# A change to a kernel

A Trainium2 kernel in raw Bass. Each change is traced through the code before it is run; then its result is given, and at the end why.

## The inputs

From the reference program:

~~~python
kernel_name = 'mk_seq_postln_d2_jaxref_r8_9fad40'
~~~

The reference program's inputs, by name, type and shape:

~~~text
L0_attn_x: float32 [32, 256, 128]
L0_attn_Wq: float32 [128, 128]
L0_attn_Wk: float32 [128, 128]
L0_attn_Wv: float32 [128, 128]
L0_attn_Wp: float32 [128, 128]
L0_attn_bp: float32 [128]
L0_attn_rel_embed: float32 [256, 128]
L0_ffn_router_w: float32 [128, 14]
L0_ffn_rms_w: float32 [14, 128]
L0_ffn_w1: float32 [14, 128, 256]
L0_ffn_w2: float32 [14, 256, 128]
L0_ffn_rms_w_s: float32 [2, 128]
L0_ffn_w1_s: float32 [2, 128, 256]
L0_ffn_w2_s: float32 [2, 256, 128]
L1_attn_ln1_g: float32 [128]
L1_attn_ln1_b: float32 [128]
L1_attn_Wk: float32 [128, 128]
L1_attn_Wv: float32 [128, 128]
L1_attn_Wr: float32 [128, 128]
L1_attn_Wo: float32 [128, 128]
L1_attn_time_decay: float32 [128]
L1_attn_time_first: float32 [128]
L1_attn_mix_k: float32 [128]
L1_attn_mix_v: float32 [128]
L1_attn_mix_r: float32 [128]
L1_attn_ln2_g: float32 [128]
L1_attn_ln2_b: float32 [128]
L1_attn_Wfk: float32 [128, 512]
L1_attn_Wfv: float32 [512, 128]
L1_attn_Wfr: float32 [128, 128]
L1_ffn_ln1_w: float32 [128]
L1_ffn_ln1_b: float32 [128]
L1_ffn_in_proj_w: float32 [384, 128]
L1_ffn_in_proj_b: float32 [384]
L1_ffn_out_proj_w: float32 [128, 128]
L1_ffn_out_proj_b: float32 [128]
L1_ffn_ln2_w: float32 [128]
L1_ffn_ln2_b: float32 [128]
L1_ffn_router_w: float32 [8, 128]
L1_ffn_w1: float32 [8, 128, 256]
L1_ffn_w2: float32 [8, 256, 128]
~~~

## The kernel

This version passes the check below. Parts that the changes do not touch are left out, as marked.

~~~python
from contextlib import ExitStack
import concourse.bass as bass
from concourse import mybir
ALU = mybir.AluOpType
ACT = mybir.ActivationFunctionType
AX = mybir.AxisListType
F32 = mybir.dt.float32
BF16 = mybir.dt.bfloat16
I32 = mybir.dt.int32
P = 128
B, T, D = 32, 256, 128
TOK = B * T
BLK = T // P
NPG = P // B
NT = TOK // P
NH, HD = 16, 8
# ... lines 17 to 24 left out
def scope(nc, ctx, tag):
    def sb(name, shape, dt=F32):
        return ctx.enter_context(nc.sbuf_tensor(f"{tag}_{name}", shape, dt))
    def psum(name):
        return ctx.enter_context(nc.psum_tensor(f"{tag}_{name}", [P, 512], F32))
# ... lines 30 to 48 left out
    return sb, psum, sem
class Core:
    def __init__(self, nc, ctx, a):
# ... lines 52 to 54 left out
        self.ident = sb("ident", [P, P])
# ... lines 56 to 64 left out
        self.vector_passed, self.pool_passed, self.sync_passed = (
            ctx.enter_context(nc.semaphore(x)) for x in ("vector_passed", "pool_passed", "sync_passed"))
# ... lines 67 to 72 left out
def setup(nc, c):
    with ExitStack() as ctx:
        sb, psum, sem = scope(nc, ctx, "setup")
# ... lines 76 to 79 left out
        def _(pool):
            nc.gpsimd.memset(c.ident[:, :], 0.0).then_inc(filled, 1)
# ... lines 82 to 95 left out
class Heads:
    SLOTS, AHEAD, RAWS, MV, STORES = 3, 9, 3, 32, 4
    def __init__(self, nc, ctx):
        sb, psum, sem = scope(nc, ctx, "heads")
# ... lines 100 to 131 left out
def project_heads(nc, c, heads):
# ... lines 133 to 135 left out
    with ExitStack() as ctx:
        sb, psum, sem = scope(nc, ctx, "project")
# ... lines 138 to 216 left out
        def _(act):
# ... lines 218 to 229 left out
            for i in range(PARTS // 2):
                for u in range(2):
                    for j in range(PART):
# ... lines 233 to 235 left out
                        nc.scalar.copy(qk[j][:, :], qk_bank[j % 2][:, :]).then_inc(qk_out, 1)
# ... lines 237 to 256 left out
def wait_past(eng, sem, value):
    if not isinstance(value, int) or value > 0:
        eng.wait_ge(sem, value)
def attend_relative(nc, c, heads_in):
# ... lines 261 to 266 left out
    LAG, RING = 4, 8
# ... lines 268 to 273 left out
    with ExitStack() as ctx:
        sb, psum, sem = scope(nc, ctx, "attend")
# ... lines 276 to 285 left out
        s_bank, t_bank, o_bank = [psum(f"score_bank{j}") for j in range(3)], [psum(f"turn_bank{j}") for j in range(2)], psum("out_bank")
        consts_in, x_in = sem("consts_in"), sem("x_in")
        qk_made, summed, first_centred, centred, turned, exped, pv_done = (
            sem(n) for n in ("qk_made", "summed", "first_centred", "centred", "turned", "exped", "pv_done"))
# ... lines 290 to 341 left out
        def _(pe):
# ... lines 343 to 367 left out
            def bank_free(t, what):
                at = order.index(what)
                if t == 0:
                    wait_past(pe, exped, what - LAG)
# ... lines 372 to 380 left out
                if isinstance(before, int):
                    wait_past(pe, exped, NH * now + before - LAG + 1)
                else:
                    pe.wait_ge(drained, extra_no(now, before))
            def turn(t, h):
                bank_free(t, h)
                n = NH * t + h - LAG
                pe.wait_ge(first_centred, n + 1)
                pe.wait_ge(centred, n + 1)
                bank = bank_of(h)
                for j in range(3):
                    mm = nc.tensor.transpose(bank[:, j * P:(j + 1) * P], score[:, (h - LAG) % RING, j * P:(j + 1) * P], c.ident[:, :])
                mm.then_inc(turned, 1)
            def extra(t, what):
                bank_free(t, what)
                bank = bank_of(what)
                if what == "heads":
                    pe.wait_ge(drained, extra_no(t, "outs1"))
                    for j in range(BLK):
                        mm = nc.tensor.transpose(bank[:, j * P:(j + 1) * P], heads[:, j, :, :].rearrange("p h d -> p (h d)"),
                                                 c.ident[:, :])
# ... lines 402 to 407 left out
                else:
                    half = int(what[-1])
                    pe.wait_ge(outs_ready, 2 * (t - 1) + half + 1)
                    for k in range(FOLD * BLK):
                        q, j = k // BLK, k % BLK
                        mm = nc.tensor.transpose(bank[:, k * P:(k + 1) * P], outs[:, FOLD * half + q, j * P:(j + 1) * P], c.ident[:, :])
                mm.then_inc(extra_made, 1)
            def mix(t, s, v):
# ... lines 416 to 424 left out
                for g in range(QUAD):
                    m = QUAD * quad + g
                    nc.tensor.matmul(o_bank[MV * g:MV * (g + 1), lo:lo + T], now[:, 0, m, :], prob_t[:, m % RING, 0:T],
                                     start=True, stop=False)
                for g in range(QUAD):
                    m = QUAD * quad + g
                    mm = nc.tensor.matmul(o_bank[MV * g:MV * (g + 1), lo + P:lo + T], now[:, 1, m, :], prob_t[:, m % RING, T:W],
                                          start=False, stop=True)
                mm.then_inc(pv_done, 1)
            def batch(t):
                v = t % 3
                first, last = t == 0, t == B
                for s in range(STEPS):
# ... lines 438 to 446 left out
                    if not (first and h < LAG) and not (last and h >= LAG):
                        turn(t, h)
                        turn(t, h + 1)
# ... lines 450 to 457 left out
        def _(act):
            def move_relative(no, ring, half):
                act.wait_ge(rel_made, no + 1)
                nc.scalar.copy(raw[:, ring, 2 * half:2 * half + 2, :], r_bank[:, :, 0:W]).then_inc(rel_moved, 1)
            def exponents(t, h):
                n = NH * t + h - LAG
                act.wait_ge(turned, n + 1)
                wait_past(act, pv_done, NQ * t + h // QUAD - 1 - 1)
                nc.scalar.activation(prob_t[:, (h - LAG) % RING, :], bank_of(h)[:, 0:W], ACT.Exp).then_inc(exped, 1)
            def centre(t, h):
                act.wait_ge(summed, NH * t + h + 1)
                nc.scalar.activation(score[:, h % RING, 0:P], score[:, h % RING, 0:P], ACT.Identity,
                                     bias=extreme[:, h % RING, 0:1], scale=-1.0).then_inc(first_centred, 1)
            def outputs_out(t, half):
# ... lines 472 to 474 left out
                nc.scalar.copy(outs[:, 2 * half:2 * half + 2, :].rearrange("p q t -> p (q t)"), o_bank[:, :]
                               ).then_inc(outs_ready, 1)
            def batch(t):
                first, last = t == 0, t == B
                for s in range(STEPS):
# ... lines 480 to 492 left out
                    if not (first and h < LAG) and not (last and h >= LAG):
# ... lines 494 to 500 left out
        def _(dve):
            def sum_scores(t, h, v):
# ... lines 503 to 505 left out
                wait_past(dve, turned, n - RING + 1)
                bank, row = s_bank[(v + h) % 3], h % RING
                nc.vector.tensor_tensor_reduce(
                    score[:, row, 0:P], bank[:, 0:P], rel[:, quad, h % QUAD, 0:P],
                    -SM_SCALE, 3.0e38, ALU.add, ALU.min, extreme[:, row, 0:1])
                nc.vector.tensor_tensor_reduce(
                    score[:, row, P:W], bank[:, P:W], rel[:, quad, h % QUAD, P:W],
                    SM_SCALE, -3.0e38, ALU.add, ALU.max, extreme[:, row, 1:2]).then_inc(summed, 1)
            def centre(t, h):
                dve.wait_ge(summed, NH * t + h + 1)
                nc.vector.tensor_scalar(score[:, h % RING, P:W], score[:, h % RING, P:W], extreme[:, h % RING, 1:2], None,
# ... lines 517 to 589 left out
        def _(pool):
            def take_values(t, v):
                wait_past(pool, pv_done, NQ * (t - 2))
                for k in range(BLK):
                    copy = nc.gpsimd.tensor_copy(v_now[v][:, k, :, 0:HD + 1], values[:, BLK * t + k, :, :])
                copy.then_inc(v_ready, 1)
# ... lines 596 to 625 left out
TOPK = 2
# ... lines 627 to 631 left out
GROUPS, TAKEN, LOADED = 2, 8, 4
# ... lines 633 to 635 left out
NPAIR = PAIRED * (PAIRED - 1) // 2
PAIR_STEPS = (TOK + NPAIR * (P - 1)) // P
ROW = 2 * D + 2
NOWHERE = 65536.0
FETCHED, HELD = 16, 24
# ... lines 641 to 651 left out
class Choice:
    def __init__(self, nc, ctx, name):
        self.slots = ctx.enter_context(nc.sbuf_tensor(f"{name}_slots", [P, NT * TOPK], I32))
        self.gates = ctx.enter_context(nc.sbuf_tensor(f"{name}_gates", [P, NT, TOPK], F32))
class Experts:
# ... lines 657 to 664 left out
    def prepare_choice(self, nc, ctx, choice):
# ... lines 666 to 668 left out
        self.slots, self.gates = choice.slots, choice.gates
# ... lines 670 to 674 left out
class Pairs:
    def __init__(self, nc, ctx):
        sb = lambda what, shape, dt=F32: ctx.enter_context(nc.sbuf_tensor(f"pair_{what}", shape, dt))
        self.take, self.put = sb("take", [P, PAIR_STEPS], I32), sb("put", [P, PAIR_STEPS], I32)
        self.table = sb("table", [1, -(-2 * PAIR_STEPS // LOADED) * LOADED], I32)
class Shared:
    def __init__(self, nc, kept, ctx, c, ex):
# ... lines 682 to 686 left out
        self.hid = [sb(f"hid{u}", [P, 4, T]) for u in range(2)]
        self.acc = [sb(f"acc{u}", [P, BLK * D]) for u in range(2)]
        self.weights_in, self.scaled, self.made, self.ready, self.acc_done, self.acc_out, self.added = (
            sem(x) for x in ("weights_in", "scaled", "made", "ready", "acc_done", "acc_out", "added"))
    def use(self, banks):
        self.hid_bank, self.acc_bank = banks[0:2], banks[2]
        self.acc_apart = True
    def use_two(self, banks):
        self.hid_bank, self.acc_bank = banks, banks[0]
        self.acc_apart = False
    def hidden(self, pe, t):
        if not self.acc_apart:
            wait_past(pe, self.acc_out, t)
        for k in range(4):
            if k % 2 == 0:
                wait_past(pe, self.ready, 2 * (t - 1) + k // 2 + 1)
            mm = self.nc.tensor.matmul(self.hid_bank[k // 2][:, k % 2 * T:(k % 2 + 1) * T],
                                       self.w1[:, k // 2, k % 2 * P:(k % 2 + 1) * P], self.zt[:, t * T:(t + 1) * T], start=True, stop=True)
            if k % 2:
                mm.then_inc(self.made, 1)
    def output(self, pe, t):
        pe.wait_ge(self.ready, 2 * t + 2)
        wait_past(pe, self.acc_out, t)
        for j in range(BLK):
            for k in range(4):
                mm = self.nc.tensor.matmul(self.acc_bank[:, j * D:(j + 1) * D], self.hid[t % 2][:, k, j * P:(j + 1) * P],
                                           self.w2[:, k, :], start=k == 0, stop=k == 3)
        mm.then_inc(self.acc_done, 1)
    def activate(self, act, t):
        wait_past(act, self.acc_done, t - 1)
        for b in range(2):
            act.wait_ge(self.made, 2 * t + b + 1)
            self.nc.scalar.activation(self.hid[t % 2][:, 2 * b:2 * b + 2, :].rearrange("p k t -> p (k t)"), self.hid_bank[b][:, :],
                                      ACT.Silu).then_inc(self.ready, 1)
    def keep_sum(self, act, t):
        act.wait_ge(self.acc_done, t + 1)
        wait_past(act, self.added, t - 1)
        self.nc.scalar.copy(self.acc[t % 2][:, :], self.acc_bank[:, 0:BLK * D]).then_inc(self.acc_out, 1)
    def add(self, pool, t):
        rows = self.c.rows[:, BLK * t:BLK * (t + 1), :].rearrange("p j d -> p (j d)")
        pool.wait_ge(self.acc_out, t + 1)
        self.nc.gpsimd.tensor_tensor(rows, rows, self.acc[t % 2][:, :], ALU.add).then_inc(self.added, 1)
def send_to_experts(nc, c, ex, shared, scale, bias):
    with ExitStack() as ctx:
        sb, psum, sem = scope(nc, ctx, f"{ex.name}_gate")
# ... lines 732 to 734 left out
def score_tokens(nc, c, ex, logit, shared, scale, bias):
    a, n = c.a, ex.n
    PART = 16
    with ExitStack() as ctx:
        sb, psum, sem = scope(nc, ctx, f"{ex.name}_score")
# ... lines 740 to 743 left out
        turn_bank, logit_bank = ([psum(f"{x}{u}") for u in range(2)] for x in ("turn_bank", "logit_bank"))
        if shared:
            zt = lambda g: shared.zt[:, g * GRP * P:(g + 1) * GRP * P]
            shared.use([psum(f"shared_bank{k}") for k in range(3)])
            unread_bank = psum("unread_bank")
        else:
            kept_zt = [sb(f"zt{u}", [P, GRP * P]) for u in range(2)]
            zt = lambda g: kept_zt[g % 2][:, :]
            fold_bank = psum("fold_bank")
            hidden = psum("hidden_bias")[:, 0:2 * n].rearrange("p (e k) -> p e k", k=2)
# ... lines 754 to 757 left out
        z_ready, turned, zt_done, scored, kept = (
            sem(x) for x in ("z_ready", "turned", "zt_done", "scored", "kept"))
# ... lines 760 to 783 left out
        def _(pe):
            if shared:
                for k in range(6):
                    nc.tensor.matmul(unread_bank[:, :], c.ident[:, :], c.rows[:, 4 * k:4 * k + 4, :].rearrange("p j d -> p (j d)"),
# ... lines 788 to 793 left out
            def turn(g):
                pe.wait_ge(z_ready, g + 1)
                wait_past(pe, zt_done, g - 1)
                for j in range(GRP):
                    mm = nc.tensor.transpose(turn_bank[g % 2][:, j * P:(j + 1) * P], ex.z[:, GRP * g + j, :], c.ident[:, :])
                mm.then_inc(turned, 1)
# ... lines 800 to 806 left out
            def shared_experts(g):
# ... lines 808 to 810 left out
                if (g - FIRST) % 2 == 0:
                    shared.hidden(pe, t)
                else:
                    shared.output(pe, t)
            def bias_of_hidden():
                pe.wait_ge(experts_in, 48)
                for e in range(n):
                    for k in range(2):
                        mm = nc.tensor.matmul(hidden[:, e, k:k + 1], ex.w1[:, e, k * P:(k + 1) * P], shift[:, :],
                                              start=True, stop=True)
                mm.then_inc(multiplied, 1)
            turn(0)
            for g in range(groups):
                if g + 1 < groups:
                    turn(g + 1)
# ... lines 826 to 831 left out
        def _(act):
# ... lines 833 to 836 left out
            for g in range(groups):
                act.wait_ge(turned, g + 1)
                if not shared:
                    wait_past(act, scored, g - 1)
                nc.scalar.copy(zt(g), turn_bank[g % 2][:, :]).then_inc(zt_done, 1)
                if shared and g > FIRST:
                    t = (g - 1 - FIRST) // 2
                    if (g - 1 - FIRST) % 2 == 0:
                        shared.activate(act, t)
                    else:
                        shared.keep_sum(act, t)
                if g == groups - 2 and bias is not None:
                    act.wait_ge(multiplied, 1)
                    nc.scalar.copy(ex.w1[:, :, H2:], hidden[:, :, :]).then_inc(hidden_kept, 1)
# ... lines 851 to 911 left out
def choose_experts(nc, c, ex, logit, shared):
    n = ex.n
    names = ("peak", "centred", "total", "recip", "gate", "g0", "is0", "score0", "best0", "first0", "rest",
# ... lines 915 to 918 left out
    with ExitStack() as ctx:
        sb, psum, sem = scope(nc, ctx, f"{ex.name}_choose")
        earlier_f, earlier, every = sb("earlier_f", [P, P]), sb("earlier", [P, P], BF16), sb("every", [P, P], BF16)
        rank_i, rank_f = sb("rank_int", [P, n], I32), sb("rank", [P, n])
        tile_i, tile_f = sb("tile_int", [1, GROUPS, ex.group_steps], I32), sb("tile_no", [1, GROUPS, ex.group_steps])
        peak, total, recip = (sb(x, [P, NT]) for x in ("peak", "total", "recip"))
# ... lines 925 to 940 left out
        COLS, S = PART * TOPK, ex.group_steps
# ... lines 942 to 947 left out
        rank_bank, tile_bank = ([psum(f"{x}{u}") for u in range(2)] for x in ("rank_bank", "tile_bank"))
        token_bank = tile_bank[0]
        if shared:
            shared.use([psum(f"shared_bank{k}") for k in range(3)])
            unread_bank = psum("unread_bank")
# ... lines 953 to 970 left out
        def _(act):
            act.wait_ge(vector_did, vec(0, "centred"))
            nc.scalar.activation(e_x[:, :, :], centred[:, :, :], ACT.Exp).then_inc(exped, 1)
            if shared:
                for t in range(SCORED, EARLY):
                    shared.activate(act, t)
# ... lines 977 to 980 left out
        def _(pe):
            def shared_experts(t):
                if shared:
                    shared.hidden(pe, t)
# ... lines 985 to 997 left out
            for k in range(3):
                nc.tensor.matmul(unread_bank[:, :], c.ident[:, :], ones[:, :, :, :].rearrange("p g e j -> p (g e j)")[:, 0:512], start=True, stop=True)
# ... lines 1000 to 1012 left out
        def _(dve):
# ... lines 1014 to 1027 left out
            nc.vector.tensor_reduce(total[:, :], e_x[:, :, :], AX.X, ALU.add).then_inc(vector_did, 1)
            did("total")
            nc.vector.reciprocal(recip[:, :], total[:, :]).then_inc(vector_did, 1)
# ... lines 1031 to 1131 left out
            for k in range(TOPK):
                if shared:
                    nc.vector.tensor_tensor(ex.gates[:, :, k], top[:, k, :], gate_inv[:, :], ALU.mult)
                else:
                    nc.vector.tensor_copy(ex.gates[:, :, k], top[:, k, :])
# ... lines 1137 to 1149 left out
def route(nc, c, ex, shared):
    a = c.a
    S, CH, RING, DEEP = ex.group_steps, 4, 8, 3
# ... lines 1153 to 1155 left out
    with ExitStack() as ctx:
        sb, psum, sem = scope(nc, ctx, f"{ex.name}_route")
        at_low, at_token = ([sb(f"{x}{u}", [P, w]) for u in range(2)] for x, w in (("at_low", P), ("at_token", S)))
        valued, inverse_made, listed = sem("valued"), sem("inverse_made"), sem("listed")
        rows_sb, y = sb("rows_sb", [P, TAKEN, D]), sb("y", [P, 2, CH, D])
        w1_now = [sb(f"w1_now{r}", [P, H2 + 2]) for r in range(RING)]
        rows_t, hid = ([sb(f"{x}{u}", shape) for u in range(DEEP)] for x, shape in (("rows_t", [P, P]), ("hid", [P, 2, P])))
        banks = [psum(f"bank{k}") for k in range(8)]
        hid_bank, token_bank = banks[0:2], banks[2]
        turn_bank, y_bank = banks[3:4], banks[4:6]
        TURNS, YS = len(turn_bank), len(y_bank)
        taken = c.indirect[f"{ex.name}_taken"]
        rows_out = [sem(f"rows_out{r}") for r in range(2)]
        w1_in = [sem(f"w1_in{r}") for r in range(RING)]
        turned, rows_ready, hid_made, hid_ready, y_made, y_ready = (
            sem(x) for x in ("turned", "rows_ready", "hid_made", "hid_ready", "y_made", "y_ready"))
        shared.use_two(banks[6:8])
        every = STEPS // (B - EARLY)
        late = {every * k + j: (t, what) for k, t in enumerate(range(EARLY, B)) for j, what in ((2, "hidden"), (5, "output"))}
# ... lines 1175 to 1180 left out
        def _(pool):
            pool.wait_ge(c.tokens_out[ex.name], 16 * 4)
            for s in range(STEPS):
                if s == S:
                    pool.wait_ge(listed, 1)
                wait_past(pool, turned, s - TAKEN + 1)
                nc.gpsimd.indirect_dma_start(rows_sb[:, s % TAKEN, :], None, c.tokens,
# ... lines 1188 to 1190 left out
        def _(sp):
            for s in range(STEPS):
                if s % LOADED == 0:
                    experts = experts_of(mybir.EngineType.SP, s)
                if s >= RING:
                    sp.wait_ge(hid_made, s - RING + 1)
                sp.dma_start(w1_now[s % RING][:, :], flat(ex.w1[:, bass.ds(experts[s % LOADED], 1), :])).then_inc(w1_in[s % RING], 16)
            for r in range(RING):
                sp.wait_ge(w1_in[r], 16 * len(range(r, STEPS, RING)))
# ... lines 1200 to 1202 left out
        def _(pe):
            def turn(s):
                pe.wait_ge(taken[s % TAKEN], 16 * (s // TAKEN + 1))
                wait_past(pe, rows_ready, s - TURNS + 1)
                nc.tensor.transpose(turn_bank[s % TURNS][:, 0:P], rows_sb[:, s % TAKEN, :], c.ident[:, :]
                                    ).then_inc(turned, 1)
            def hidden(s):
                u, r = s % 2, s % RING
                pe.wait_ge(w1_in[r], 16 * (s // RING + 1))
                pe.wait_ge(rows_ready, s + 1)
                wait_past(pe, hid_ready, s - 1)
                for k in range(2):
                    mm = nc.tensor.matmul(hid_bank[u][:, k * P:(k + 1) * P], w1_now[r][:, k * P:(k + 1) * P],
                                          rows_t[s % DEEP][:, :], start=True, stop=True)
                mm.then_inc(hid_made, 1)
            def output(s, e):
                pe.wait_ge(hid_ready, s + 1)
                wait_past(pe, y_ready, s - YS + 1)
                for k in range(2):
                    w = flat(ex.w2[:, bass.ds(e, 1), k * D:(k + 1) * D])
                    mm = nc.tensor.matmul(y_bank[s % YS][:, 0:D], hid[s % DEEP][:, k, :], w, start=k == 0, stop=k == 1)
# ... lines 1224 to 1228 left out
            turn(0)
            turn(1)
            hidden(0)
            turn(2)
            hidden(1)
            for s in range(STEPS):
                if s % LOADED == 0:
                    experts = experts_of(mybir.EngineType.PE, s)
                if s + 3 < STEPS:
                    turn(s + 3)
                if s + 2 < STEPS:
                    hidden(s + 2)
# ... lines 1241 to 1243 left out
                if s in late:
                    t, what = late[s]
                    if what == "hidden":
                        shared.hidden(pe, t)
# ... lines 1248 to 1250 left out
        def _(act):
# ... lines 1252 to 1256 left out
            def rows_transposed(s):
                act.wait_ge(turned, s + 1)
                if s >= DEEP:
                    act.wait_ge(hid_made, s - DEEP + 1)
                nc.scalar.copy(rows_t[s % DEEP][:, :], turn_bank[s % TURNS][:, 0:P]).then_inc(rows_ready, 1)
            def activate(s):
                u = s % 2
                act.wait_ge(hid_made, s + 1)
                if s >= DEEP:
                    act.wait_ge(y_made, s - DEEP + 1)
                src = hid_bank[u][:, 0:2 * P].rearrange("p (k t) -> p k t", k=2)
                nc.scalar.activation(hid[s % DEEP][:, :, :], src, ACT.Silu).then_inc(hid_ready, 1)
            rows_transposed(0)
            rows_transposed(1)
            activate(0)
            rows_transposed(2)
            activate(1)
            for s in range(STEPS):
                if s + 3 < STEPS:
                    rows_transposed(s + 3)
                if s + 2 < STEPS:
                    activate(s + 2)
                if s % CH == 1 and s > CH:
                    store(s // CH - 1)
                if s in late and late[s][1] == "hidden":
                    shared.activate(act, late[s][0])
# ... lines 1283 to 1285 left out
        def _(dve):
# ... lines 1287 to 1290 left out
            def output(s):
# ... lines 1292 to 1295 left out
                nc.vector.tensor_copy(y[:, q % 2, s % CH, :], y_bank[s % YS][:, 0:D]).then_inc(y_ready, 1)
# ... lines 1297 to 1314 left out
def choose_pairs(nc, c, ex, pairs, logit, groups):
    n, S = ex.n, PAIR_STEPS
# ... lines 1317 to 1319 left out
    names = ("peak", "centred", "total", "recip", "gate", "g0", "is0", "score0", "best0", "first0", "rest",
# ... lines 1321 to 1326 left out
    with ExitStack() as ctx:
        sb, psum, sem = scope(nc, ctx, "pairs")
# ... lines 1329 to 1338 left out
        peak, total, recip = (sb(x, [P, NT]) for x in ("peak", "total", "recip"))
# ... lines 1340 to 1358 left out
        total_bank, token_bank, table_bank, unread_bank = (psum(x) for x in ("total_bank", "token_bank", "table_bank", "unread_bank"))
# ... lines 1360 to 1383 left out
        def _(act):
# ... lines 1385 to 1387 left out
            nc.scalar.copy(lows[:, :, :], bcast(low_i[:, :], COLS)).then_inc(spread, 1)
            nc.scalar.copy(steps[:, :, :], bcast(step_i[:, :], COLS)).then_inc(spread, 1)
            nc.scalar.copy(batch_no[:, :], batch_i[:, :]).then_inc(spread, 1)
            act.wait_ge(vector_did, vec(0, "chosen"))
            nc.scalar.copy(firsts[:, :, :], chosen[:, :, :]).then_inc(copied, 1)
# ... lines 1393 to 1406 left out
        def _(pe):
# ... lines 1408 to 1423 left out
            for k in range(2):
                mm = nc.tensor.matmul(table_bank[0:1, k * P:(k + 1) * P], experts[:, k:k + 1], c.ident[:, :], start=True, stop=True)
            mm.then_inc(tabled, 1)
        @block.vector
        def _(dve):
# ... lines 1429 to 1434 left out
            nc.vector.tensor_reduce(total[:, :], e_x[:, :, :], AX.X, ALU.add).then_inc(vector_did, 1)
# ... lines 1436 to 1438 left out
            did("total")
            nc.vector.reciprocal(recip[:, :], total[:, :]).then_inc(vector_did, 1)
# ... lines 1441 to 1542 left out
            nc.vector.tensor_reduce(larger_less[:, :], at_least[:, :], AX.X, ALU.add).then_inc(vector_did, 1)
            did("larger_less")
            nc.vector.scalar_tensor_tensor(out=triangle[:, :], in0=larger_less[:, :], scalar=1.0, in1=larger_less[:, :],
                                           op0=ALU.add, op1=ALU.mult).then_inc(vector_did, 1)
            did("triangle")
            nc.vector.scalar_tensor_tensor(out=rest_no[:, :], in0=triangle[:, :], scalar=-0.5, in1=passed[:, :],
                                           op0=ALU.mult, op1=ALU.add).then_inc(vector_did, 1)
            nc.vector.tensor_scalar(experts[:, 0:1], larger_less[:, :], -1.0, float(n - 2), ALU.mult, ALU.add).then_inc(vector_did, 1)
            did("rest_no")
            nc.vector.tensor_scalar(experts[:, 1:2], rest_no[:, :], -1.0, float(n - 1), ALU.mult, ALU.add).then_inc(vector_did, 1)
            dve.wait_ge(inverted, PARTS)
            nc.vector.tensor_copy(numbers[:, :], token_bank[:, 0:S]).then_inc(vector_did, 1)
            did("part_number")
            nc.vector.tensor_tensor(numbers[:, :], numbers[:, :], token_bank[:, S:2 * S], ALU.add).then_inc(vector_did, 1)
            did("number")
            nc.vector.tensor_scalar(pairs.take[:, :], numbers[:, :], -1.0, 0.0, ALU.add, ALU.max)
            nc.vector.tensor_scalar(empty[:, :], numbers[:, :], 0.5, NOWHERE, ALU.is_lt, ALU.mult).then_inc(vector_did, 1)
            did("empty")
            nc.vector.scalar_tensor_tensor(out=pairs.put[:, :], in0=empty[:, :], scalar=-1.0, in1=numbers[:, :],
                                           op0=ALU.add, op1=ALU.add)
            dve.wait_ge(tabled, 1)
            table = pairs.table[:, 0:2 * S].rearrange("p (s k) -> p s k", k=2)
            nc.vector.memset(pairs.table[:, 2 * S:], 0)
# ... lines 1566 to 1572 stand in the diff
    with ExitStack() as ctx:
        sb, psum, sem = scope(nc, ctx, "duo")
        rows_sb, sum1 = sb("rows_sb", [P, FETCHED, ROW]), sb("sum1", [P, D])
        w1_now = [sb(f"w1_now{r}", [P, H2 + 2]) for r in range(RING)]
        rows_t, hid = ([sb(f"{x}{u}", shape) for u in range(DEEP)] for x, shape in (("rows_t", [P, P]), ("hid", [P, 4, P])))
# ... lines 1578 to 1584 stand in the diff
            sem(x) for x in ("turned", "rows_ready", "hid_made", "hid_ready", "y_made"))
        eps_set, half_added, added, stats_done, moments_done, rooted, inverted, kept = (
            sem(x) for x in ("eps_set", "half_added", "added", "stats_done", "moments_done", "rooted", "inverted", "kept"))
        block = ctx.enter_context(nc.Block())
        def experts_of(engine, s):
            return nc.values_load_multi_w_load_instructions(
                pairs.table[0:1, 2 * s:2 * s + LOADED], [engine], min_val=0, max_val=ex.n - 1,
                skip_runtime_bounds_check_because="the choice counts the pairs passed and takes the minimum with the last one")[1]
        @block.gpsimd
        def _(pool):
            pool.wait_ge(c.tokens_out[ex.name], 16 * 4 * NPG)
            pool.wait_ge(c.gates_out, 16 * 4 * NPG)
            def gather(s):
                wait_past(pool, turned, s - FETCHED + 1)
                wait_past(pool, added, s - FETCHED + 1)
                nc.gpsimd.indirect_dma_start(rows_sb[:, s % FETCHED, :], None, c.pair_rows,
                                             bass.IndirectOffsetOnAxis(pairs.take[:, s:s + 1], 0)).then_inc(fetched[s % FETCHED], 16)
            def scatter(s):
                pool.wait_ge(kept, s + 1)
                nc.gpsimd.indirect_dma_start(rows_out, bass.IndirectOffsetOnAxis(pairs.put[:, s:s + 1], 0), total[:, s % HELD, :], None,
                                             bounds_check=TOK - 1, oob_is_err=False).then_inc(scattered[s % HELD], 16)
            for s in range(-LEAD, S + LAG):
                if 0 <= s + LEAD < S:
                    gather(s + LEAD)
                if 0 <= s - LAG:
                    scatter(s - LAG)
            for u in range(HELD):
                pool.wait_ge(scattered[u], 16 * len(range(u, S, HELD)))
        @block.sync
        def _(sp):
            for s in range(S):
                if 2 * s % LOADED == 0:
                    experts = experts_of(mybir.EngineType.SP, s)
                for j in range(2):
                    r = (2 * s + j) % RING
                    wait_past(sp, hid_ready, s - RING // 2 + 1)
                    sp.dma_start(w1_now[r][:, :], flat(ex.w1[:, bass.ds(experts[2 * s % LOADED + j], 1), :])).then_inc(w1_in[r], 16)
        @block.tensor
        def _(pe):
            def turn(s):
                pe.wait_ge(fetched[s % FETCHED], 16 * (s // FETCHED + 1))
                wait_past(pe, rows_ready, s - 1)
# ... lines 1627 to 1661 stand in the diff
        def _(act):
            def rows_transposed(s):
                act.wait_ge(turned, s + 1)
                wait_past(act, hid_made, s - DEEP + 1)
                nc.scalar.copy(rows_t[s % DEEP][:, :], turn_bank[s % 2][:, 0:P]).then_inc(rows_ready, 1)
            def activate(s):
                act.wait_ge(hid_made, s + 1)
                wait_past(act, y_made, s - DEEP + 1)
# ... lines 1670 to 1676 stand in the diff
                lo, count = BATCH * k % HELD, ends[k] - BATCH * k
                act.wait_ge(eps_set, 1)
# ... lines 1679 to 1694 stand in the diff
        @block.vector
        def _(dve):
            def add_outputs(s):
                row, done = s % FETCHED, s % HELD
                gates = rows_sb[:, row, 2 * D:]
# ... lines 1700 to 1711 stand in the diff
                wait_past(dve, moments_done, s)
                nc.vector.bn_stats(stats[:, :], total[:, s % HELD, :]).then_inc(stats_done, 1)
            def aggregate(s):
                dve.wait_ge(stats_done, s + 1)
                nc.vector.bn_aggr(moments[:, s % HELD, :], stats[:, :]).then_inc(moments_done, 1)
            def invert(k):
                lo, count = BATCH * k % HELD, ends[k] - BATCH * k
                dve.wait_ge(rooted, k + 1)
                nc.vector.reciprocal(rstd[:, lo:lo + count], std[:, lo:lo + count]).then_inc(inverted, 1)
            def keep(s):
                if s % BATCH == 0:
                    invert(batch_of(s))
                dve.wait_ge(inverted, batch_of(s) + 1)
                at = s % HELD
                nc.vector.tensor_scalar(total[:, at, :], total[:, at, :], moments[:, at, 0:1], rstd[:, at:at + 1],
                                        ALU.subtract, ALU.mult).then_inc(kept, 1)
            nc.vector.memset(eps[:, :], LN_EPS).then_inc(eps_set, 1)
            for s in range(S + LAG):
                if s < S:
                    add_outputs(s)
                if s >= LAG:
                    keep(s - LAG)
# ... lines 1734 to 1736 left out
def load_columns(sp, a, names, dst, done):
    for k, name in enumerate(names):
        sp.dma_start(dst[:, k:k + 1], a[name]).then_inc(done, 16)
class BatchConstants:
    HB, LOADS = 4, 16 * 6
    def __init__(self, nc, ctx):
        self.nc = nc
        sb, psum, sem = scope(nc, ctx, "fixed")
# ... lines 1745 to 1778 left out
def recur(nc, c, choice, groups, fixed):
# ... lines 1780 to 1782 left out
    DEEP, SUMS, GOT, LEAD = 4, 4, 4, 3
    with ExitStack() as ctx:
        sb, psum, sem = scope(nc, ctx, "recur")
# ... lines 1786 to 1793 left out
        e_k, half_tanh, gated, both = ([sb(f"{x}{u}", [P, T]) for u in range(2)] for x in ("e_k", "half_tanh", "gated", "both"))
# ... lines 1795 to 1797 left out
        x1, fresh = ([sb(f"{x}{u}", [P, BLK, w]) for u in range(DEEP)] for x, w in (("x1_", D), ("fresh", D + 1)))
        got, sum1 = [sb(f"got{r}", [P, BLK * TOPK, D]) for r in range(GOT)], sb("sum1", [P, BLK, D])
        total = [sb(f"total{u}", [P, BLK, D]) for u in range(SUMS)]
# ... lines 1801 to 1805 left out
        turn_bank, turn2_bank, gate_bank, out_bank = (psum(x) for x in ("turn_bank", "turn2_bank", "gate_bank", "out_bank"))
        kv_bank, key_bank = ([psum(f"{x}{u}") for u in range(2)] for x in ("kv_bank", "key_bank"))
        loaded, decayed, folded, zero_set = sem("loaded"), sem("decayed"), sem("folded"), sem("zero_set")
        z_ready, turned, xn_ready, made, exped, tanhed, o_made = (
            sem(x) for x in ("z_ready", "turned", "xn_ready", "made", "exped", "tanhed", "o_made"))
# ... lines 1811 to 1820 left out
        stored, regrouped = [sem(f"stored{u}") for u in range(DEEP)], sem("regrouped")
# ... lines 1822 to 1824 left out
        turns = range(-LEAD, B + 8)
# ... lines 1826 to 1830 left out
        def _(sp):
# ... lines 1832 to 1838 left out
            def regroup(t):
                sp.wait_ge(stored[t % DEEP], 16 * (t // DEEP + 1))
                sp.dma_start(groups[t::B, :, 0:D + 1], c.x3[t].rearrange("(g n) d -> n g d", n=NPG)).then_inc(regrouped, 16)
            for t in range(B):
                sp.wait_ge(kept, t + 1)
                sp.wait_ge(rest_done, t + 1)
                sp.dma_start(c.x3[t].rearrange("(j p) d -> p j d", p=P), fresh[t % DEEP][:, :, :]).then_inc(stored[t % DEEP], 16)
# ... lines 1846 to 1852 left out
        def _(pe):
            pe.wait_ge(folded, 4)
            def turn(t):
                pe.wait_ge(z_ready, t + 1)
                wait_past(pe, xn_ready, t)
                for j in range(BLK):
                    mm = nc.tensor.transpose(turn_bank[:, j * P:(j + 1) * P], z[t % 2][:, j, :], c.ident[:, :])
                mm.then_inc(turned, 1)
# ... lines 1861 to 1880 left out
            def turn_second(t):
                pe.wait_ge(z2_ready, t + 1)
                wait_past(pe, yn_ready, t)
                for j in range(BLK):
                    mm = nc.tensor.transpose(turn2_bank[:, j * P:(j + 1) * P], z2[t % 2][:, j, :], c.ident[:, :])
# ... lines 1886 to 1912 left out
            for i in turns:
# ... lines 1914 to 1919 left out
                if live(i):
                    turn(i)
# ... lines 1922 to 1928 left out
        def _(act):
# ... lines 1930 to 1934 left out
            def normalise(src, out, turn, root, shift, done):
                for j in range(BLK):
                    e = nc.scalar.activation(out[:, j, 0:D], src[:, j, :], ACT.Identity, bias=shifts[turn % 2][:, shift, j:j + 1],
                                             scale=roots[turn % 2][:, root, j:j + 1])
                e.then_inc(done, 1)
# ... lines 1940 to 1945 left out
            def normalise_first(t):
                act.wait_ge(shifted, scales_made(t - 1))
                wait_past(act, turned, t - 1)
# ... lines 1949 to 1952 left out
            def normalise_second(t):
                act.wait_ge(shifted, scales_made(t + 2))
                wait_past(act, turned2, t - 1)
                normalise(x1[t % DEEP], z2[t % 2], t + 2, 1, 1, z2_ready)
# ... lines 1957 to 1980 left out
            def affine(t):
                act.wait_ge(turned, t + 1)
                wait_past(act, made, 3 * t - 3)
                nc.scalar.activation(xn[t % 2][:, 1:], turn_bank[:, 0:T], ACT.Identity, bias=cols[:, 4:5], scale=cols[:, 3:4]
                                     ).then_inc(xn_ready, 1)
            def normalise_third(t):
                act.wait_ge(shifted, scales_made(t + 6))
                if t >= DEEP:
                    act.wait_ge(stored[t % DEEP], 16 * (t // DEEP))
                normalise(total[t % SUMS], fresh[t % DEEP], t + 6, 2, 2, kept)
# ... lines 1991 to 2018 left out
        def _(dve):
# ... lines 2020 to 2024 left out
            def first_sum(t):
                dve.wait_ge(gathered[t % GOT], 16 * BLK * TOPK * (t // GOT + 1))
                wait_past(dve, summed, t)
                for j in range(BLK):
                    at = BLK * t + j
                    s = nc.vector.scalar_tensor_tensor(out=sum1[:, j, :], in0=got[t % GOT][:, TOPK * j, :],
                                                       scalar=choice.gates[:, at, 0:1], in1=c.rows[:, at, :],
                                                       op0=ALU.mult, op1=ALU.add)
                s.then_inc(half_summed, 1)
            def second_sum(t):
                dve.wait_ge(half_summed, t + 1)
                for j in range(BLK):
                    at = BLK * t + j
                    s = nc.vector.scalar_tensor_tensor(out=c.rows[:, at, :], in0=got[t % GOT][:, TOPK * j + 1, :],
                                                       scalar=choice.gates[:, at, 1:2], in1=sum1[:, j, :],
# ... lines 2040 to 2045 left out
            def aggregate(k, t, turn):
                dve.wait_ge(stats_done[k], t + 1)
                for j in range(BLK):
                    s = nc.vector.bn_aggr(moments[turn % 2][:, k, j, :], stats[k][:, j, :])
                s.then_inc(moments_done, 1)
            def shift(turn):
                u, t = turn % 2, turn - 6
                dve.wait_ge(rooted, scales_made(turn))
# ... lines 2054 to 2057 left out
                if live(t):
                    if t >= DEEP:
                        dve.wait_ge(stored[t % DEEP], 16 * (t // DEEP))
                    wait_past(dve, rest_done, t)
                    nc.vector.tensor_tensor(ratio2[:, :], roots[u][:, 2, :], roots[u][:, 4, :], ALU.mult).then_inc(ratio2_done, 1)
            def keep_scale(turn):
                u, t = turn % 2, turn - 6
                dve.wait_ge(ratio2_done, t + 1)
                nc.vector.tensor_tensor(fresh[t % DEEP][:, :, D], ratio2[:, :], bases[u][:, 2, :], ALU.mult).then_inc(rest_done, 1)
# ... lines 2067 to 2080 left out
            def add_output(t):
                dve.wait_ge(o_made, t + 1)
                dve.wait_ge(row_ready, t + 1)
                wait_past(dve, z2_ready, t - DEEP + 1)
                nc.vector.tensor_tensor(x1[t % DEEP][:, :, :].rearrange("p j d -> p (j d)"),
# ... lines 2086 to 2108 left out
            def add_second(t):
                dve.wait_ge(gated2_done, t + 1)
                dve.wait_ge(doubled, t + 1)
                sums = total[t % SUMS][:, :, :].rearrange("p j d -> p (j d)")
                nc.vector.tensor_tensor(sums, sums, gated2[:, :], ALU.add).then_inc(totalled, 1)
            def double(t):
                wait_past(dve, kept, t - SUMS + 1)
                nc.vector.tensor_tensor(total[t % SUMS][:, :, :], x1[t % DEEP][:, :, :], c.rows[:, BLK * t:BLK * (t + 1), :],
# ... lines 2117 to 2129 left out
            for i in turns:
# ... lines 2131 to 2148 left out
                if live(i - 2):
                    dve.wait_ge(x1_done, i - 1)
                    spread(1, i - 2, x1[(i - 2) % DEEP])
# ... lines 2152 to 2169 left out
                if live(i - 5):
                    dve.wait_ge(totalled, i - 4)
                    spread(2, i - 5, total[(i - 5) % SUMS])
        @block.gpsimd
        def _(pool):
# ... lines 2175 to 2199 left out
            for i in turns:
                ahead = i + LEAD
# ... lines 2202 to 2213 left out
def attend_batches(nc, c, groups, fixed, ex, logit, scale, bias):
    a = c.a
    HB = fixed.HB
# ... lines 2217 to 2220 left out
    with ExitStack() as ctx:
        sb, psum, sem = scope(nc, ctx, "batch")
# ... lines 2223 to 2237 left out
        peak, total = sb("peak", [P, NPG * HB]), sb("total", [P, NPG * HB])
# ... lines 2239 to 2243 left out
        turn_bank, q_bank, k_bank, v_bank, s_bank, p_bank, o_bank, x_bank = (
            psum(x) for x in ("turn_bank", "q_bank", "k_bank", "v_bank", "s_bank", "p_bank", "o_bank", "x_bank"))
# ... lines 2246 to 2260 left out
        z_ready, turned, hn_ready, q_made, k_made, q_ready, k_ready = (
            sem(x) for x in ("z_ready", "turned", "hn_ready", "q_made", "k_made", "q_ready", "k_ready"))
# ... lines 2263 to 2376 left out
        def _(pe):
# ... lines 2378 to 2381 left out
            def turn_rows(q):
# ... lines 2383 to 2385 left out
                for j in range(SLOTS):
                    mm = nc.tensor.transpose(positions(turn_bank, j), ex.z[:, SLOTS * q + j, :], c.ident[:, :])
# ... lines 2388 to 2405 left out
            def turn(f):
                pe.wait_ge(z_ready, f + 1)
                if f >= 5:
                    pe.wait_ge(rows_moved, f - 4)
                for s in range(SLOTS):
                    mm = nc.tensor.transpose(positions(turn_bank, s), z[:, s, :], c.ident[:, :])
                mm.then_inc(turned, 1)
# ... lines 2413 to 2431 left out
            def turn_probs(g, u):
# ... lines 2433 to 2435 left out
                for n in range(NPG):
                    mm = nc.tensor.transpose(p_bank[:, n * P:(n + 1) * P], flat_p[:, n * P:(n + 1) * P], c.ident[:, :])
# ... lines 2438 to 2458 left out
            def step(f, v, first=False, last=False):
                for s in range(SLOTS):
# ... lines 2461 to 2468 left out
                    if not last:
                        if s == 0:
                            turn(f + 1)
# ... lines 2472 to 2480 left out
            turn(0)
# ... lines 2482 to 2501 left out
        def _(act):
            act.wait_ge(loaded, loads)
            act.wait_ge(folded, 3)
            def prepare(f):
                wait_past(act, turned, f)
# ... lines 2507 to 2510 left out
            def affine(f, v):
                act.wait_ge(turned, f + 1)
                nc.scalar.activation(hn[v][:, :], turn_bank[:, :], ACT.Identity, bias=cols[:, 1:2], scale=cols[:, 0:1]
# ... lines 2514 to 2521 left out
            def probs_out(g):
                act.wait_ge(p_turned, g + 1)
                act.wait_ge(o_made, g)
                nc.scalar.copy(prob_t[:, :], p_bank[:, :]).then_inc(p_out, 1)
# ... lines 2526 to 2528 left out
            def outputs_out(g):
                act.wait_ge(o_made, g + 1)
                wait_past(act, x_made, g - 1)
                for b in range(HB):
                    at = slice(P // HB * b, P // HB * (b + 1))
                    x = nc.scalar.copy(out_t[g % 2][at, :, :], o_bank[at, :].rearrange("p (n h s) -> p n h s", n=NPG, h=HB)[:, :, b, :])
                x.then_inc(o_out, 1)
            def values_out(f):
                act.wait_ge(v_made, f + 1)
                wait_past(act, v_stored, 16 * f)
                nc.scalar.copy(v_rows[:, :, :].rearrange("p g d -> p (g d)"), v_bank[:, :]).then_inc(v_out, 1)
            def move_rows(q):
                act.wait_ge(rows_turned, q + 1)
                wait_past(act, scored, q)
                nc.scalar.copy(zt[:, :], turn_bank[:, :]).then_inc(rows_moved, 1)
# ... lines 2544 to 2581 left out
        def _(dve):
# ... lines 2583 to 2585 left out
            nc.vector.tensor_copy(ident_bf[:, :], c.ident[:, :])
# ... lines 2587 to 2598 left out
            def sums(g, u):
                dve.wait_ge(exped, g + 1)
                nc.vector.tensor_reduce(total[:, :], e_x[u][:, :, :], AX.X, ALU.add).then_inc(totalled, 1)
                dve.wait_ge(totalled, g + 1)
                nc.vector.reciprocal(recip[u][:, :], total[:, :]).then_inc(recip_done, 1)
# ... lines 2604 to 2741 left out
~~~

## The check

Each version is built for the chip and then run in the instruction-level simulator with its race detector on. The run must end, and the outputs must be finite and agree with the reference within bounds. A version can fail by a data race, a semaphore race, a deadlock, NaN or inf, wrong values, a read of memory that it has not written, or a refusal by the build. The simulator fills memory that was never written with NaN and refuses most reads of bytes that still belong to an earlier tile. The race detector takes semaphore waits and drains, with what follows from them, as order. Queue order serves between TensorE's matmuls and transposes, except in the row-tile case below; on another engine it does not order a compute instruction's write after an earlier compute instruction's read, whatever the distance. It also counts as data races, when nothing orders them, two engines on one PSUM bank and 32-partition quadrant, reads included; two matmuls from different row tiles of one tiling mode into one bank and quadrant; and two Pool instructions in which different Q7 cores both read or both write the same 16 partitions, the cores being counted from each operand's start partition. A wait on an engine's compute instruction covers its earlier compute instructions. Most reads of SBUF or PSUM bytes last written under another tensor's name are refused, padding included.

## Change 1, to the kernel above

~~~diff
--- before.py
+++ after.py
@@ -1566,7 +1566,8 @@
             for k in range(2):
                 nc.vector.tensor_copy(table[:, :, k], table_bank[0:1, k * P:k * P + S])
 def route_pairs(nc, c, ex, pairs, out):
-    S, BATCH, RING, DEEP, LEAD, LAG = PAIR_STEPS, 8, 12, 3, 14, 10
+    S, BATCH, RING, DEEP, LEAD, LAG = PAIR_STEPS, 8, 16, 5, 14, 10
+    TURNED, HIDDEN = 5, 3
     batch_of = lambda s: s // BATCH
     ends = [min(BATCH * (k + 1), S) for k in range(-(-S // BATCH))]
     rows_out = out.rearrange("s t d -> (s t) d")
@@ -1578,7 +1579,7 @@
         total, moments = sb("total", [P, HELD, D]), sb("moments", [P, HELD, 2])
         stats, eps = sb("stats", [P, 6]), sb("eps", [P, 1])
         std, rstd = sb("std", [P, HELD]), sb("rstd", [P, HELD])
-        turn_bank, hid_bank, y_bank = ([psum(f"{x}{u}") for u in range(k)] for x, k in (("turn_bank", 2), ("hid_bank", 3), ("y_bank", 3)))
+        turn_bank, hid_bank, y_bank = ([psum(f"{x}{u}") for u in range(k)] for x, k in (("turn_bank", 2), ("hid_bank", 4), ("y_bank", 2)))
         fetched, scattered = c.indirect["moe1_taken"], c.indirect["moe1_scattered"]
         w1_in = [sem(f"w1_in{r}") for r in range(RING)]
         turned, rows_ready, hid_made, hid_ready, y_made = (
@@ -1627,35 +1628,34 @@
                 nc.tensor.transpose(turn_bank[s % 2][:, 0:P], rows_sb[:, s % FETCHED, 0:D], c.ident[:, :]).then_inc(turned, 1)
             def hidden(s):
                 pe.wait_ge(rows_ready, s + 1)
-                wait_past(pe, hid_ready, s - 2)
+                wait_past(pe, hid_ready, s - 3)
                 for j in range(2):
                     r = (2 * s + j) % RING
                     pe.wait_ge(w1_in[r], 16 * ((2 * s + j) // RING + 1))
                     for k in range(2):
-                        mm = nc.tensor.matmul(hid_bank[s % 3][:, (2 * j + k) * P:(2 * j + k + 1) * P], w1_now[r][:, k * P:(k + 1) * P],
+                        mm = nc.tensor.matmul(hid_bank[s % 4][:, (2 * j + k) * P:(2 * j + k + 1) * P], w1_now[r][:, k * P:(k + 1) * P],
                                               rows_t[s % DEEP][:, :], start=True, stop=True)
                 mm.then_inc(hid_made, 1)
             def output(s, experts):
                 pe.wait_ge(hid_ready, s + 1)
-                wait_past(pe, added, s - 2)
+                wait_past(pe, added, s - 1)
                 for j in range(2):
                     for k in range(2):
                         w = flat(ex.w2[:, bass.ds(experts[j], 1), k * D:(k + 1) * D])
-                        mm = nc.tensor.matmul(y_bank[s % 3][:, j * D:(j + 1) * D], hid[s % DEEP][:, 2 * j + k, :], w,
+                        mm = nc.tensor.matmul(y_bank[s % 2][:, j * D:(j + 1) * D], hid[s % DEEP][:, 2 * j + k, :], w,
                                               start=k == 0, stop=k == 1)
                 mm.then_inc(y_made, 1)
-            turn(0)
-            turn(1)
-            hidden(0)
-            turn(2)
-            hidden(1)
+            for s in range(TURNED):
+                turn(s)
+                if s >= TURNED - HIDDEN:
+                    hidden(s - TURNED + HIDDEN)
             for s in range(S):
                 if 2 * s % LOADED == 0:
                     experts = experts_of(mybir.EngineType.PE, s)
-                if s + 3 < S:
-                    turn(s + 3)
-                if s + 2 < S:
-                    hidden(s + 2)
+                if s + TURNED < S:
+                    turn(s + TURNED)
+                if s + HIDDEN < S:
+                    hidden(s + HIDDEN)
                 at = 2 * s % LOADED
                 output(s, experts[at:at + 2])
         @block.scalar
@@ -1670,7 +1670,7 @@
                 for j in range(2):
                     r = (2 * s + j) % RING
                     for k in range(2):
-                        x = nc.scalar.activation(hid[s % DEEP][:, 2 * j + k, :], hid_bank[s % 3][:, (2 * j + k) * P:(2 * j + k + 1) * P],
+                        x = nc.scalar.activation(hid[s % DEEP][:, 2 * j + k, :], hid_bank[s % 4][:, (2 * j + k) * P:(2 * j + k + 1) * P],
                                                  ACT.Gelu, bias=w1_now[r][:, H2 + k:H2 + k + 1])
                 x.then_inc(hid_ready, 1)
             def root(k):
@@ -1679,16 +1679,15 @@
                 act.wait_ge(moments_done, ends[k])
                 wait_past(act, inverted, k - HELD // BATCH + 1)
                 nc.scalar.activation(std[:, lo:lo + count], moments[:, lo:lo + count, 1], ACT.Sqrt, bias=eps[:, 0:1]).then_inc(rooted, 1)
-            rows_transposed(0)
-            rows_transposed(1)
-            activate(0)
-            rows_transposed(2)
-            activate(1)
+            for s in range(TURNED):
+                rows_transposed(s)
+                if s >= TURNED - HIDDEN:
+                    activate(s - TURNED + HIDDEN)
             for s in range(S):
-                if s + 3 < S:
-                    rows_transposed(s + 3)
-                if s + 2 < S:
-                    activate(s + 2)
+                if s + TURNED < S:
+                    rows_transposed(s + TURNED)
+                if s + HIDDEN < S:
+                    activate(s + HIDDEN)
                 if s - 1 in ends:
                     root(batch_of(s - 2))
             root(len(ends) - 1)
@@ -1700,12 +1699,12 @@
                 dve.wait_ge(y_made, s + 1)
                 dve.wait_ge(fetched[row], 16 * (s // FETCHED + 1))
                 wait_past(dve, added, s)
-                nc.vector.scalar_tensor_tensor(out=sum1[:, :], in0=y_bank[s % 3][:, 0:D], scalar=gates[:, 0:1], in1=rows_sb[:, row, D:2 * D],
+                nc.vector.scalar_tensor_tensor(out=sum1[:, :], in0=y_bank[s % 2][:, 0:D], scalar=gates[:, 0:1], in1=rows_sb[:, row, D:2 * D],
                                                op0=ALU.mult, op1=ALU.add).then_inc(half_added, 1)
                 dve.wait_ge(half_added, s + 1)
                 if s >= HELD:
                     dve.wait_ge(scattered[done], 16 * (s // HELD))
-                nc.vector.scalar_tensor_tensor(out=total[:, done, :], in0=y_bank[s % 3][:, D:2 * D], scalar=gates[:, 1:2], in1=sum1[:, :],
+                nc.vector.scalar_tensor_tensor(out=total[:, done, :], in0=y_bank[s % 2][:, D:2 * D], scalar=gates[:, 1:2], in1=sum1[:, :],
                                                op0=ALU.mult, op1=ALU.add).then_inc(added, 1)
             def spread(s):
                 dve.wait_ge(added, s + 1)
~~~

### Trace

1. The diff, in order.
 - Constants: `RING` 12→16, `DEEP` 3→5, new `TURNED, HIDDEN = 5, 3`. `RING` and `DEEP` size `w1_now`, `w1_in`, `rows_t` and `hid`.
 - PSUM: `hid_bank` 3→4, `y_bank` 3→2, `turn_bank` stays 2.
 - PE `hidden`: wait `hid_ready` s-2→s-3, bank s%4.
 - PE `output`: wait `added` s-2→s-1, bank s%2.
 - PE prologue and loop: turns run 5 ahead (was 3), hiddens 3 ahead (was 2).
 - ACT: reads `hid_bank[s % 4]`; prologue and loop take the same new distances.
 - DVE: two reads of `y_bank[s % 2]`.

2. Space. PSUM is 2+4+2 = 8 banks of one `[P, 512]` fp32 tensor each, as 2+3+3 was. In SBUF, `rows_t` adds 2×512 = 1024 bytes and `hid` adds 2×2048 = 4096. `w1_now` adds 4 tensors of (H2+2)×4; with two 128-column halves that is 1032 each, 4128 in all. Growth is about 9 KiB. The live total cannot be formed from the printed lines. Among the visible large residents are `c.rows` 32 KiB, `rows_sb` 16×ROW×4 = 16512 bytes and `total` 12288, these three together far under 208 KiB. Four more semaphores join a scope with 5+8 others and two indirect lists of 16 and 24; nothing points to running out of them.

3. Does `y_bank` with two slots lose data? `output(s)` runs `wait_past(pe, added, s - 1)`. At s=2 it needs `added`>=1, so add 0 is complete, and bank 0 is rewritten. At s=50 it needs 49, so add 48 is complete. `added` is incremented by the second DVE read of the bank, and that wait covers the earlier read of `[:, 0:D]`. While DVE reads bank s%2, PE writes only the other one. The bank is ordered on both sides, `y_made` being the forward wait.

4. `hid_bank` with four slots: `hidden(s)` waits `hid_ready` >= s-3, so activate(s-4) is done. hidden(3): no wait, bank 3 is unused. hidden(4): `hid_ready`>=1, bank 0 read. `hid_ready` hangs on the last of four activations, and completion of it covers the other three. Each of the four matmuls is `start=True, stop=True` on its own 128 columns, so cleared bits harm no open sum. In `output`, the j=0 pair finishes before the j=1 pair starts. All hid matmuls are full 128-row ones, so no row tiles differ.

5. `turn_bank` is still two deep with turns going five ahead. Is the wait enough? `wait_past(pe, rows_ready, s - 1)`: turn(2) needs `rows_ready`>=1, turn(5) needs 4. Thus copy s-2 has left bank s%2 whatever the distance.

6. `rows_t`, five slots. `rows_transposed(s)` waits `hid_made` >= s-4: at s=5 hidden(0) is complete, at s=50 hidden(45) is. Slot s%5 was last read by s-5. The forward edge is `rows_ready` >= s+1 in `hidden`. No gap.

7. `hid`, five slots. `activate(s)` waits `y_made` >= s-4, which means output(s-5) has completed its reads. At s=5 this is `y_made`>=1. `output(s)` waits `hid_ready` >= s+1.

8. `w1_now`, 16 slots. SP waits `hid_ready` >= s-16//2+1 = s-7 and rewrites slots (2s+j)%16, last used by step s-8. At s=8 it needs 1: activate(0) has read the bias from slots 0 and 1, and it had waited on hidden(0). PE waits `16 * ((2 * s + j) // RING + 1)`: 16 for s=0..7, 32 for s=8. Only one DMA is in flight on each `w1_in[r]`, since the next is issued after a consumer passed its wait. ACT's read of the bias columns is ordered through `hid_made`. The tensors `w1_now12` to `w1_now15` are filled whole by DMA before any read.

9. Prologue by hand. PE: turn0, turn1, turn2 (`rows_ready`>=1), hidden0 (1), turn3 (2), hidden1 (2), turn4 (3), hidden2 (3). ACT: rows0, rows1, rows2, activate0 (`hid_made`>=1), rows3, activate1, rows4, activate2. turn3 needs rows1, which depends only on turn1. rows3 follows activate0, which needs hidden0, issued before turn3. No cycle.

10. First loop trips. PE s=0: turn5 needs `rows_ready`>=4, hidden3 needs 4, output0 needs `hid_ready`>=1. ACT: rows5 needs `turned`>=6 and `hid_made`>=1; activate3 needs `hid_made`>=4. rows3 precedes activate1 on ACT, needing only turn3 and hidden0, so turn5 proceeds. At s=1, hidden4 needs `hid_ready`>=1. Fine.

11. Could the batch root deadlock with the deeper lookahead? root(0) comes at ACT s=9, after rows14 and activate12. These need turn14 and hidden12, both at PE s=9, behind output8, which needs `added`>=7; activate12 also needs `y_made`>=8. DVE meets `invert(0)` in keep(0) at its s=10, after `add_outputs(10)`. With ACT held at root(0), PE still makes output9 and output10: turn15 needs `rows_ready`>=14, hidden13 needs 14 and `hid_ready`>=10, all given. So `moments_done` can reach 8, if the aggregates fall by DVE trip 10; the DVE lines near the loop's end are left out, and are unchanged. The pattern shifts by 8 for later batches.

12. Gathers. turn14 needs gather14, issued in pool trip 0, waiting on nothing positive. In general turn(s+5) at PE trip s needs gather(s+5), pool trip s-9, behind scatter(s-20), hence `kept` s-19, finished in DVE trip s-10. That lies behind PE. gather(s) itself waits `turned` and `added` >= s-15, protecting slot s%16. The lead of 14 exceeds 5.

13. Tail. `s + TURNED < S` and `s + HIDDEN < S` stand on both PE and ACT, so each turns and activates 0..S-1 once. `experts` feeds only `output(s)`, reloaded on even s; hidden uses the SP copies, so lookahead never needs a later expert register on PE. The final `root(len(ends) - 1)` follows as before.

14. Weighing. Every ring size matches its wait and modulus, and neither the prologue nor root closes a cycle. The riskiest new access is PE's rewrite of `y_bank[s % 2]` against DVE's reads, closed by `wait_past(pe, added, s - 1)`. What remains is the unformed space total and the hidden aggregate lines. The forecast is a pass.

Verdict before the run: it passes the check (chance of passing: 91 in 100).

### Result

The version passed the check.

## Why change 1 passed

A near version failed with a data race:

~~~text
PsumBankConflict: PSUM bank conflict (core 0): PE WRITE(duo_turn_bank) and the earlier Activation READ(duo_turn_bank) both use PSUM bank 0, partitions 0-31, and nothing orders them: the earlier instruction is Activation instruction #2981 and engine PE is only synchronized with Activation instructions through #2980.
Prior Instruction I-45953 : ACT TensorCopy wait:S[duo_turned]>=1 out=[dt.float32@duo_rows_t0_set:[[128, 128], [1, 128]]] in=[dt.float32@duo_turn_bank_set:[[512, 128], [1, 128]]]  update:S[duo_rows_ready]++1
[cut]
~~~

From that version to this one (the hunks that bear on the fault; 3 others are left out):

~~~diff
--- before.py
+++ after.py
@@ -1580,6 +1580,5 @@
         stats, eps = sb("stats", [P, 6]), sb("eps", [P, 1])
         std, rstd = sb("std", [P, HELD]), sb("rstd", [P, HELD])
-        turn_bank = psum("turn_bank").rearrange("p (u c) -> p u c", c=P)
-        hid_bank, y_bank = ([psum(f"{x}{u}") for u in range(k)] for x, k in (("hid_bank", 4), ("y_bank", 3)))
+        turn_bank, hid_bank, y_bank = ([psum(f"{x}{u}") for u in range(k)] for x, k in (("turn_bank", 2), ("hid_bank", 4), ("y_bank", 2)))
         fetched, scattered = c.indirect["moe1_taken"], c.indirect["moe1_scattered"]
         w1_in = [sem(f"w1_in{r}") for r in range(RING)]
@@ -1626,6 +1625,6 @@
             def turn(s):
                 pe.wait_ge(fetched[s % FETCHED], 16 * (s // FETCHED + 1))
-                wait_past(pe, rows_ready, s - 3)
-                nc.tensor.transpose(turn_bank[:, s % 4, :], rows_sb[:, s % FETCHED, 0:D], c.ident[:, :]).then_inc(turned, 1)
+                wait_past(pe, rows_ready, s - 1)
+                nc.tensor.transpose(turn_bank[s % 2][:, 0:P], rows_sb[:, s % FETCHED, 0:D], c.ident[:, :]).then_inc(turned, 1)
             def hidden(s):
                 pe.wait_ge(rows_ready, s + 1)
@@ -1665,5 +1664,5 @@
                 act.wait_ge(turned, s + 1)
                 wait_past(act, hid_made, s - DEEP + 1)
-                nc.scalar.copy(rows_t[s % DEEP][:, :], turn_bank[:, s % 4, :]).then_inc(rows_ready, 1)
+                nc.scalar.copy(rows_t[s % DEEP][:, :], turn_bank[s % 2][:, 0:P]).then_inc(rows_ready, 1)
             def activate(s):
                 act.wait_ge(hid_made, s + 1)
~~~

The place most easily broken is the transpose bank, because `TURNED` lets PE run five turns ahead while ACT is still copying. Two things keep it right: `turn_bank` is two separate banks, used as `turn_bank[s % 2]`, and PE's turn waits `wait_past(pe, rows_ready, s - 1)`. Copy s-2 has therefore left the bank before turn(s) writes it, and copy s-1 reads the other bank.

The near version put four column slots in one bank, `turn_bank[:, s % 4, :]`, with `wait_past(pe, rows_ready, s - 3)`. That wait emits nothing for turns 1 to 3, and in later turns it covers only the copies through s-4; the `rows_ready` waits in `hidden` add some order but none precedes turn(1). The columns were disjoint, but the bank was the same. The message names ACT's copy into `duo_rows_t0_set` with `duo_turned`>=1, which is copy 0. It says PE is synchronized only through #2980, one short of #2981. The PE write is likely turn(1), which the message does not name.

The rule comes from the message and the PSUM page of the Trainium skill: two engines on one bank and quadrant must be ordered, whatever the columns.

The second turn bank took a bank from `y_bank` (1+4+3 became 2+4+2). That is why output now waits `added` to s-1.

On a chip. No chip run of this version is shown, and a pass in the simulator leaves that open.

The trace in hindsight. The forecast was right. Step 5 decided it: turn(2) needs `rows_ready`>=1 and turn(5) needs 4, so copy s-2 has left bank s%2. Step 3 closes the same question for the smaller `y_bank`. Step 14 ranked the `y_bank` rewrite as riskiest; its closing line holds, while the near run failed on the turn bank that step 5 had closed. Two doubts rested on left-out lines: the SBUF total in step 2, and the place of the aggregates in DVE's loop in step 11. The pass settles both for the build and the simulator.

To carry over. When a PE-to-ACT lookahead is deepened, count PSUM slots in banks, not columns: for each PE write, check that a wait covers every earlier ACT read of that same bank and quadrant, including the first trips where `wait_past` emits nothing.
